# A change to a kernel

A Trainium2 kernel in raw Bass. Each change is traced through the code before it is run; then its result is given, and at the end why.

## The inputs

From the reference program:

~~~python
kernel_name = 'mk_xattn_ffn_d2_seqx_r8_52d185'
~~~

The reference program's inputs, by name, type and shape:

~~~text
x: float32 [4, 256, 256]
ctx_512: float32 [4, 256, 64]
mask_SxS2_bk1: bool [256, 256]
mask_BxS2_bf0: bool [4, 256]
L0_xattn_Wq: float32 [2048, 256]
L0_xattn_w_kc_q: float32 [16, 128, 192]
L0_xattn_w_kc_kv: float32 [16, 128, 64]
L0_xattn_W_qr: float32 [16, 192, 64]
L0_xattn_W_kr: float32 [16, 64, 64]
L0_xattn_Wo: float32 [256, 2048]
L0_ffn_w_fc: float32 [1024, 256]
L0_ffn_w_proj: float32 [256, 1024]
L1_xattn_Wq: float32 [64, 64]
L1_xattn_bq: float32 [64]
L1_xattn_Wk: float32 [64, 64]
L1_xattn_bk: float32 [64]
L1_ffn_w_router: float32 [256]
L1_ffn_b_router: float32 []
L1_ffn_norm1_w: float32 [256]
L1_ffn_wv: float32 [256, 256]
L1_ffn_bv: float32 [256]
L1_ffn_wo: float32 [256, 256]
L1_ffn_norm2_w: float32 [256]
L1_ffn_w_gate: float32 [256, 704]
L1_ffn_w_up: float32 [256, 704]
L1_ffn_w_down: float32 [704, 256]
~~~

## The kernel

This version passes the check below. Parts that the changes do not touch are left out, as marked.

~~~python
from contextlib import ExitStack
import concourse.bass as bass
from concourse import mybir
ALU = mybir.AluOpType
ACT = mybir.ActivationFunctionType
AX = mybir.AxisListType.X
F32 = mybir.dt.float32
F32R = mybir.dt.float32r
BF16 = mybir.dt.bfloat16
U16 = mybir.dt.uint16
U8 = mybir.dt.uint8
FP8 = mybir.dt.float8e4
ABSMAX = bass.bass_isa.ReduceOp.absmax
P = 128
B, S, D = 4, 256, 256
TOK = B * S
NT = TOK // P
DK = D // P
H, K, DC, DCQ, R = 16, 128, 64, 192, 64
PAIRS = H // 2
RT = 2 * DCQ // P
CH = 512
# ... lines 23 to 26 left out
HK1 = 64
FP8_MAX = 448.0
FP8_SHARED = 240.0
MASKED = -1.5e38
OUT_BANK = (0, 7, 2, 4)
PREPS = 3
WARM = 24
UNITS = 4
PROBS = UNITS
SCORE_BANK = (1, 3, 5, 6)
QK_BANK = (0, 2, 4, 5)
GATE_PAIR = (0, 1, 3, 2, 0, 1, 1, 0, 1, 0, 1, 0)
# ... lines 39 to 44 stand in the diff
MLP_BANK = (6, 7, 1, 3, 6, 7, 6, 7)
QSTEPS = 2 * RT
ALLQ = PAIRS * QSTEPS
GROUPS = 2 * PAIRS
SCALE_ROUND = GROUPS - 4
QUIET = GROUPS - 2
OWN_FIRST = (1, QUIET - 1, QUIET)
def folds_at(g):
    p = g // 2 + 2
    if p >= PAIRS:
        return (None, None)
    return ((p, 0), None) if g % 2 == 0 else ((p, 1), (p, 2))
def late_fold_at(g):
    p = (g + 1) // 2
    return p if g % 2 and 2 <= p < PAIRS else None
HALF = DCQ // 2
Q_BANK = (0, 1, 3, 4, 5, 6)
PIECE = 512
W8_PIECES = 2 * DK * FF0 // PIECE
# ... lines 64 to 80 left out
def build(nc, x, ctx_t, ctx_n, blob, const_a, const_b, wq1_t, wk1_t, attn_mask, key_mask,
          w_fc_t, w_proj_t, small, w_router, wv_t, wo, w_gate, w_up, w_down, out):
    with ExitStack() as ctx:
        def sb(name, shape, dt=F32):
            return ctx.enter_context(nc.sbuf_tensor(name, shape, dt))
        def sem(name):
            return ctx.enter_context(nc.semaphore(name))
# ... lines 88 to 91 left out
        ctxT = sb("ctxT", [P, 2, TOK])
        ktmp = sb("ktmp", [P, TOK])
        weights_only = ctx.enter_context(ExitStack())
        blobs = weights_only.enter_context(nc.sbuf_tensor("blobs", [P, NBLOB * BLOB], F32, side="right"))
# ... lines 96 to 101 left out
        wfc8 = sb("wfc8", [P, DK, FF0], BF16)
        wpr8 = sb("wpr8", [P, FT0, D], BF16)
        bf_m = sb("bf_m", [P, 2, TOK], BF16)
# ... lines 105 to 108 left out
        c_ve = sb("c_ve", [P, NT])
        c_y = sb("c_y", [P, NT])
# ... lines 111 to 121 left out
        minus_half = sb("minus_half", [P, NT])
# ... lines 123 to 139 left out
        with ExitStack() as loop_only:
            def part(name, shape, dt=F32R):
                return loop_only.enter_context(nc.sbuf_tensor(name, shape, dt))
            cT = part("cT", [P, PAIRS, TOK], F32)
            wkvo = part("wkvo", [P, PAIRS, D], F32)
            prob += [part(f"prob_{i}", [P, 2, S], F32) for i in range(1, PROBS - 1)]
            probT = [part(f"probT_{i}", [P, 2, S], F32) for i in range(2)]
            kva = part("kva", [P, NT, DC], F32)
            xnT = [part(f"xnT{i}", [P, DK, TOK]) for i in range(2)]
            w1 = [[part(f"w1_{j}_{i}", [P, DK, 2 * DCQ]) for i in range(2)] for j in range(2)]
            wqk = [part(f"wqk_{j}", [P, 2 * P], F32) for j in range(2)]
            uT = [part(f"uT_{j}", [P, CH], F32) for j in range(2)]
            rot_low = [part(f"rot_low{j}", [P, 2, CH], F32) for j in range(2)]
            rot_up = part("rot_up", [P, 2, CH], F32)
# ... lines 154 to 159 stand in the diff
        tail_all = sb("tail_all", [P, 2 * 2 * RT * CH])
        qk1 = sb("qk1", [P, NT, S])
        mbias = sb("mbias", [P, NT, S])
        wr = sb("wr", [P, D])
        with ExitStack() as attention_only:
            def early(name, shape, dt=F32):
                return attention_only.enter_context(nc.sbuf_tensor(name, shape, dt))
            relu = early("relu", [P, FT0, TOK])
            wvs = early("wvs", [P, DK, D])
            wos = early("wos", [P, DK, D])
            ctx1 = early("ctx1", [HK1, TOK])
            proj1 = early("proj1", [HK1, 2, TOK])
            mA = early("mA", [P, 2, S], U8)
            mK = early("mK", [P, B, S], U8)
            wqk1 = early("wqk1", [HK1, 2, HK1])
        weights_only.close()
        gated_hi = sb("gated_hi", [P, FT1, CH], F32R)
        gated_lo = sb("gated_lo", [P, FT1, CH], F32R)
        tail_hi = sb("tail_hi", [P, DK, CH], F32R)
        tail_lo = sb("tail_lo", [P, DK, CH], F32R)
        tailT = sb("tailT", [P, DK, TOK])
        h_rows = sb("h_rows", [P, NT, D])
        at_rows = sb("at_rows", [P, NT, D])
        tails = [tail_all[:, i * 2 * RT * CH:(i + 1) * 2 * RT * CH].rearrange("p (a r s) -> p a r s", a=2, r=RT)
# ... lines 184 to 187 left out
        h8_top = t16[:, 0:FT0 * TOK].rearrange("p (f t) -> p f t", f=FT0)
        h8_base = tail_all[:].bitcast(FP8)[:, 2 * FT0 * TOK:3 * FT0 * TOK].rearrange("p (f t) -> p f t", f=FT0)
        x8_base, x8_above, x8_below = (w.rearrange("p (t d) -> p t d", t=NT)
                                       for w in (tail_all[:].bitcast(FP8)[:, 2 * FT0 * TOK:2 * FT0 * TOK + NT * D],
                                                 bf_m[:, 0, :].bitcast(FP8), bf_m[:, 1, :].bitcast(FP8)))
        x8T = t16[:, FT0 * TOK + NT * D:FT0 * TOK + NT * D + DK * TOK].rearrange("p (k t) -> p k t", k=DK)
        h8_half = [w[:, 0:TOK].rearrange("p (f s) -> p f s", f=FT0)
                   for w in (bf_m[:, 0, :].bitcast(FP8), bf_m[:, 1, :].bitcast(FP8), prob[0][:, 0, :].bitcast(FP8))]
        wg = blobs[:, 0:DK * FF1].rearrange("p (a b) -> p a b", a=DK)
        wu = blobs[:, DK * FF1:2 * DK * FF1].rearrange("p (a b) -> p a b", a=DK)
        wvo = cb[:, 0:DK * D].rearrange("p (a b) -> p a b", a=DK)
        bvo = cb[:, DK * D:(DK + 1) * D]
        bvb = cb[:, (DK + 1) * D:(DK + 1) * D + DK * P].rearrange("p (a b) -> p a b", a=DK)
        bank = [ctx.enter_context(nc.psum_tensor(f"bank{i}", [P, 512], F32)) for i in range(8)]
        pq, pu = [bank[0], bank[7]], bank[2]
        pS, pV, last_pV = [bank[i] for i in SCORE_BANK], bank[4], [bank[1], bank[3]]
        def fold_bank(f, i):
            if f < 2:
                return bank[i] if f == 0 and i < 3 else bank[7]
# ... lines 207 to 213 left out
        d_wqk1, d_fc, d_pr, d_ffn1, d_wvo, d_out = (sem(n) for n in
                                                    ("d_wqk1", "d_fc", "d_pr", "d_ffn1", "d_wvo", "d_out"))
        dve_step, pool_step = sem("dve_step"), sem("pool_step")
        variance_ready, power_ready = sem("variance_ready"), sem("power_ready")
        ident16_ready = sem("ident16_ready")
        norm_ready, gate_done = sem("norm_ready"), sem("gate_done")
        turned = sem("turned")
        turned_copied = sem("turned_copied")
        qk_ready, qk_copied = sem("qk_ready"), sem("qk_copied")
        kv_turned, kv_ready, kva_ready = (sem(n) for n in ("kv_turned", "kv_ready", "kva_ready"))
        prep_ready, w1_high, w1_parts = sem("prep_ready"), sem("w1_high"), sem("w1_parts")
# ... lines 225 to 230 stand in the diff
        u_ready, u_copied = sem("u_ready"), sem("u_copied")
        scores_ready, max_ready, probs_ready = sem("scores_ready"), sem("max_ready"), sem("probs_ready")
        probsT_ready, probsT_copied = sem("probsT_ready"), sem("probsT_copied")
        sum_turned, normed, pv_ready, cT_copied = sem("sum_turned"), sem("normed"), sem("pv_ready"), sem("cT_copied")
        attn_ready, x1_ready = sem("attn_ready"), sem("x1_ready")
        wmax_ready, wmax_turned, wdiag_ready = sem("wmax_ready"), sem("wmax_turned"), sem("wdiag_ready")
        wmax_here, wscale_ready, wcast_ready, w8_ready = (sem(n) for n in
                                                         ("wmax_here", "wscale_ready", "wcast_ready", "w8_ready"))
        pad_ready, turned_max, cast_ready = sem("pad_ready"), sem("turned_max"), sem("cast_ready")
        everywhere = sem("everywhere")
        inv_ready, v_ready, x8_ready = sem("inv_ready"), sem("v_ready"), sem("x8_ready")
# ... lines 242 to 263 left out
        sinq = cb[:, B_SQ:B_SQ + RT * S].rearrange("p (r s) -> p r s", r=RT)
        def w_view(f, start, n, parts=2):
            return wb[f % NBLOB][:, start:start + parts * n].rearrange("p (h n) -> p h n", h=parts)
        def w1_parts_of(w, i, folded):
            heads = folded[:, 0:2 * DCQ].rearrange("p (h u n) -> p h u n", h=2, u=2)
            shared = w[:, i, 2 * P:3 * P].rearrange("p (u h n) -> p h u n", u=2, h=2)
            return ((w[:, i, 0:2 * P].rearrange("p (h u n) -> p h u n", h=2, u=2), heads[:, :, :, 0:DC]),
                    (shared, heads[:, :, :, DC:HALF]))
        def w8_piece(j):
            half, lo = j // (W8_PIECES // 2), j % (W8_PIECES // 2) * PIECE
            dst = (wfc8, wpr8)[half][:].rearrange("p a b -> p (a b)")
            return half, (wst, wst2)[half][:, lo:lo + PIECE], dst[:, lo:lo + PIECE], \
# ... lines 276 to 281 stand in the diff
            return h_rows[:, t, :]
        def atbuf(t):
            return at_rows[:, t, :]
        def res_bank(t):
            return bank[t]
        def vo_bank(i):
            return (bank[1][:, 0:D], bank[3][:, 0:D], bank[1][:, D:2 * D])[i]
        def silu(n):
            return tails[0][:, n % 2, 0, :]
        def gatedT(ft):
            return [tails[0][:, 0, 1, :], tails[0][:, 0, 2, :], tails[0][:, 1, 1, :], tails[0][:, 1, 2, :],
                    tails[1][:, 0, 0, :], tails[1][:, 0, 1, :]][ft][0:rows_of(ft), :]
        def rows_of(ft):
            return min(P, FF1 - ft * P)
        def gate_bank(n):
            return bank[2 * GATE_PAIR[n]]
        def up_bank(n):
            return bank[2 * GATE_PAIR[n] + (n % FT1 < FT1 - 1)]
        def down_bank(t):
            return bank[DOWN_BANK[t]]
        full = (FT1 - 1) * P
        wgu_parts = [(w[:, :, lo:hi], slice(to, to + hi - lo)) for w, tos in ((wg, (0, 2 * full)), (wu, (full, full + FF1)))
                     for (lo, hi), to in zip(((0, full), (full, FF1)), tos)]
        wd_parts = ((slice(0, P), slice(0, WD_CUT[0])), (slice(0, P), slice(WD_CUT[0], WD_CUT[1])),
                    (slice(0, FF1 % P), slice(WD_CUT[1], FT1)))
        block = ctx.enter_context(nc.Block())
        @block.sync
        def _(sp):
# ... lines 310 to 321 left out
            sp.dma_start(wst.rearrange("p (k f) -> p k f", k=DK),
# ... lines 323 to 326 left out
            for f in range(NBLOB, PAIRS):
# ... lines 328 to 334 left out
            sp.wait_ge(outer_ready, PAIRS)
            sp.dma_start(wg, w_gate.rearrange("(k p) f -> p k f", p=P)).then_inc(d_gate, 16)
            sp.dma_start(wu, w_up.rearrange("(k p) f -> p k f", p=P)).then_inc(d_gate, 16)
            sp.wait_ge(scores_ready, UNITS * GROUPS)
# ... lines 339 to 342 left out
            sp.dma_start(mK[:].rearrange("p b s -> p (b s)"),
                         key_mask.rearrange("(o b) s -> o (b s)", o=1).to_broadcast([P, TOK])).then_inc(d_mask, 16)
# ... lines 345 to 353 left out
        def _(pool):
# ... lines 355 to 359 left out
            def power(n, a, b, o):
                pool.wait_ge(variance_ready, n)
                pool.tensor_tensor(o, a, b, ALU.pow).then_inc(power_ready, 1)
            pool.memset(ones, 1.0).then_inc(ones_ready, 1)
            in_order(pool.memset(minus_half[:], -0.5))
            pool.memset(cast[:], 0.0)
            for i in range(2):
                power(i + 1, c_ve[:, 4 * i:4 * i + 4], minus_half[:, 4 * i:4 * i + 4], c_y[:, 4 * i:4 * i + 4])
# ... lines 368 to 382 left out
            kt = bf_m[:].rearrange("p a t -> p (a t)").bitcast(F32)[:, 0:NT * DC].rearrange("p (b a d) -> p b a d", b=B, a=2)
            cx = ctxn.rearrange("p (b a) d -> p b a d", b=B)
            kv_rows = kva[:]
            ka = kv_rows.rearrange("p (b a) d -> p b a d", b=B)
# ... lines 387 to 389 left out
            for a in range(2):
                pool.tensor_tensor(ka[:, :, a, :], cx[:, :, a, :], cosn[:, a, :].unsqueeze(1).to_broadcast([P, B, DC]),
                                   ALU.mult)
                for lo, other in ((0, hd), (hd, 0)):
                    ins = pool.tensor_tensor(kt[:, :, a, lo:lo + hd], cx[:, :, a, other:other + hd],
                                             sinn[:, a, lo:lo + hd].unsqueeze(1).to_broadcast([P, B, hd]), ALU.mult)
# ... lines 396 to 403 left out
            for g in range(GROUPS):
                n = g + 2
                norm_probs(UNITS * g)
                norm_probs(UNITS * g + 1)
                norm_probs(UNITS * g + 2)
                if n < GROUPS:
                    join(n, 0)
                norm_probs(UNITS * g + 3)
                if n < GROUPS:
                    join(n, 1)
                    join(n, 2)
            pool.wait_ge(d_small, 16)
            pool.wait_ge(rot_ready, ALLQ)
            for k in range(DK):
# ... lines 418 to 423 stand in the diff
            def mask_rows(b):
                mb = mbias[:, 2 * b:2 * b + 2, :]
                kb = ktmp[:, b * S:(b + 1) * S].unsqueeze(1).to_broadcast([P, 2, S])
                if b < 2:
                    in_order(pool.tensor_scalar(mb, mA[:], MASKED, None, ALU.mult))
# ... lines 429 to 439 stand in the diff
                w, cols = wgu_parts[i]
                pool.wait_ge(wgu_rounded, n + 1)
                pool.tensor_tensor(wgu_rest[:, :, cols], w, wgu_high[:, :, cols].bitcast(F32), ALU.subtract)\
                    .then_inc(wgu_low, 1)
            def powers(n, gr, a, o):
                lo, hi = gr * NT // 2, (gr + 1) * NT // 2
                power(n, a[:, lo:hi], minus_half[:, lo:hi], o[:, lo:hi])
            def shifted_tiles(gr):
                pool.wait_ge(vo_copied, 3)
                for t in range(gr * NT // 2, (gr + 1) * NT // 2):
                    pool.wait_ge(norm_ready, NT + t + 1)
                    pool.tensor_tensor(atbuf(t), xn[:, t, :], bvo, ALU.add).then_inc(shifted_ready, 1)
            powers(4, 0, c_ve, c_y)
            powers(5, 0, c_ve, c_y)
            powers(6, 0, c_q, c_y1)
            shifted_tiles(0)
            powers(7, 0, c_ve, c_y)
            powers(8, 1, c_ve, c_y)
            powers(9, 1, c_ve, c_y)
            powers(10, 1, c_q, c_y1)
            shifted_tiles(1)
            powers(11, 1, c_ve, c_y)
# ... lines 462 to 467 left out
        def _(act):
            def turned_copy(first, dst, done, parts):
                for n, i in enumerate(parts):
                    act.wait_ge(turned, first + n + 1)
                    act.copy(dst[:, i % 2, (i // 2) * CH:(i // 2 + 1) * CH], bank[4 + i][:]).then_inc(done, 1)
            def fold_copy(f, i):
# ... lines 474 to 478 left out
                if i < 2:
                    for to, src in w1_parts_of(w1[f % 2][0], i, pW):
                        ins = act.copy(to, src)
                    ins.then_inc(w1_high, 1)
                elif i == 2:
                    act.copy(wqk[f % 2][:], pW[:, 0:2 * P]).then_inc(wqk_ready, 1)
                else:
                    act.copy(wkvo[:, f, :], pW[:, 0:D]).then_inc(wkvo_ready, 1)
            fold_copy(0, 0)
            fold_copy(0, 1)
            turned_copy(0, xnT[0], turned_high, (0, 1))
# ... lines 490 to 494 left out
            turned_copy(2, xnT[0], turned_high, (2, 3))
            def u_copy(n):
                act.wait_ge(u_ready, 2 * (n + 1))
                if n >= 2:
                    act.wait_ge(scores_ready, UNITS * (n - 1))
                act.copy(uT[n % 2][:], pu[:]).then_inc(u_copied, 1)
            fold_copy(0, 3)
            fold_copy(1, 0)
            for i in range(2):
                act.wait_ge(kv_turned, i + 1)
                act.copy(ktmp[:, i * CH:(i + 1) * CH], bank[i][:]).then_inc(kv_ready, 1)
# ... lines 506 to 520 left out
            def turned_probs(n):
                act.wait_ge(probsT_ready, n + 1)
                if n >= UNITS:
                    act.wait_ge(pv_ready, n // UNITS)
                act.copy(probT[n % UNITS][:].rearrange("p a s -> p (a s)"), pS[n % UNITS][:]).then_inc(probsT_copied, 1)
            def context_copy(g):
                act.wait_ge(pv_ready, g + 1)
                act.copy(cT[:, g // 2, g % 2 * CH:(g % 2 + 1) * CH], pV[:]).then_inc(cT_copied, 1)
            def last_context_copy(a):
                act.wait_ge(pv_ready, GROUPS + a)
                at = CH + a * S
                act.copy(cT[:, PAIRS - 1, at:at + S], last_pV[a][:, 0:S]).then_inc(cT_copied, 1)
            def wd_round(i):
# ... lines 534 to 539 stand in the diff
                if j >= 4:
                    act.wait_ge(w8_ready, j - 3)
                act.activation(step, src, ACT.Abs, scale=wsi20[:, half:half + 1])
                act.activation(src, src, ACT.Copy, scale=wsi[:, half:half + 1]).then_inc(wcast_ready, 1)
            for g in range(QUIET):
                n = UNITS * g
                if late_fold_at(g) is not None:
                    fold_copy(late_fold_at(g), 3)
                if g:
                    context_copy(g - 1)
                exponentials(n)
                exponentials(n + 1)
                exponentials(n + 2)
                u_copy(g + 1)
                exponentials(n + 3)
                turned_probs(n)
                turned_probs(n + 1)
                first, second = folds_at(g)
                if first is not None:
                    fold_copy(*first)
                turned_probs(n + 2)
                turned_probs(n + 3)
                if second is not None:
# ... lines 563 to 584 stand in the diff
            exponentials(n)
            exponentials(n + 1)
            exponentials(n + 2)
            turned_probs(n)
            exponentials(n + 3)
            turned_probs(n + 1)
            turned_probs(n + 2)
            turned_probs(n + 3)
            last_context_copy(0)
            last_context_copy(1)
            def round_gate(i):
                act.wait_ge(d_gate, 32)
                w, cols = wgu_parts[i]
                act.copy(wgu_high[:, :, cols], w).then_inc(wgu_rounded, 1)
            def qk_copy(b):
                act.wait_ge(qk_ready, 4 + b + 1)
                act.activation(qk1[:, 2 * b:2 * b + 2, :].rearrange("p a s -> p (a s)"), bank[QK_BANK[b]][:], ACT.Copy,
                               scale=float(HK1) ** -0.5).then_inc(qk_copied, 1)
            def x8T_copies(c):
                act.wait_ge(x8T_ready, c + 1)
                for k in range(DK):
                    act.copy(x8T[:, k, c * CH:(c + 1) * CH],
                             bank[4 + 2 * c + k][:]).then_inc(x8T_copied, 1)
            def z_square(n):
                c, ft = n // FT0, n % FT0
                act.wait_ge(z_copied, n + 1)
                r = relu[:, ft, c * CH:(c + 1) * CH]
                act.activation(r, r, ACT.Square).then_inc(z2_ready, 1)
            act.wait_ge(d_mask, 32)
            for b in range(2, B):
                act.activation(mbias[:, 2 * b:2 * b + 2, :], mA[:], ACT.Copy, scale=MASKED).then_inc(mask_scaled, 1)
            act.wait_ge(d_small, 16)
            for i in range(2):
                for c in range(2):
                    n = 2 * i + c
                    act.wait_ge(qk_ready, n + 1)
                    act.activation(proj1[:, i, c * CH:(c + 1) * CH], bank[4 + n][0:HK1, :], ACT.Identity,
# ... lines 622 to 637 left out
            act.copy(bvo, vo_bank(2)).then_inc(vo_copied, 1)
# ... lines 639 to 650 left out
            act.wait_ge(w8_ready, W8_PIECES)
# ... lines 652 to 672 left out
            def tail_copy(c):
                for k in range(DK):
                    act.wait_ge(turned, 6 + 4 * c + k + 1)
                    act.activation(tail_hi[:, k, :], bank[4 + 2 * c + k][:], ACT.Copy,
# ... lines 677 to 694 left out
            def high_part(n):
# ... lines 696 to 699 left out
                act.copy(gated_hi[0:rows_of(ft), ft, :], gatedT(ft)).then_inc(gated_high, 1)
# ... lines 701 to 732 left out
        def _(dve):
# ... lines 734 to 738 left out
            def newton(n, o, lo=0, hi=NT, of=(c_ve, c_y)):
# ... lines 740 to 745 left out
            def aggregate(n, lo=0, hi=NT):
# ... lines 747 to 749 left out
                dve.tensor_scalar(c_ve[:, lo:hi], mv[:, lo:hi, 1], 1e-5, None, ALU.add).then_inc(variance_ready, 1)
                dve.wait_ge(variance_ready, n)
            def normalise(t):
                return dve.tensor_scalar(xn[:, t, :], xs[:, t, :], mv[:, t, 0:1], rstd[:, t:t + 1],
                                         ALU.subtract, ALU.mult)
            def w1_low(f, i):
                dve.wait_ge(w1_high, 2 * f + i + 1)
                for (to, src), (high, _) in zip(w1_parts_of(w1[f % 2][1], i, fold_bank(f, i)),
                                                w1_parts_of(w1[f % 2][0], i, fold_bank(f, i))):
                    ins = dve.tensor_tensor(to, src, high.bitcast(F32), ALU.subtract)
                ins.then_inc(w1_parts, 1)
            def turned_low(i):
                dst = (i % 2, slice((i // 2) * CH, (i // 2 + 1) * CH))
                dve.wait_ge(turned_high, i + 1)
                dve.tensor_tensor(xnT[1][:, dst[0], dst[1]], bank[4 + i][:], xnT[0][:, dst[0], dst[1]].bitcast(F32),
                                  ALU.subtract).then_inc(turned_copied, 1)
# ... lines 766 to 773 left out
            def rope_straight(m):
                n, r = m // RT, m % RT
                dve.wait_ge(q_ready, m + 1)
                src = q_bank(m)
                if r == 0 and n >= 2:
                    dve.wait_ge(u_ready, 2 * (n - 2) + 1)
                if r < 2 and n:
                    dve.wait_ge(joined, RT * (n - 1) + r + 1)
                if r == 2 and n >= 2:
                    dve.wait_ge(u_ready, 2 * (n - 1))
# ... lines 784 to 824 left out
            def x1_tiles(i):
                t = 2 * i
                dve.wait_ge(attn_ready, i + 1)
                dve.tensor_tensor(xs[:, t:t + 2, :].rearrange("p t d -> p (t d)"), bank[OUT_BANK[i]][:],
# ... lines 829 to 834 left out
            def wd_part(i):
                p, k = wd_parts[i]
                dve.wait_ge(wd_rounded, i + 1)
                dve.tensor_tensor(wd_rest[p, k, :], wd[p, k, :], wd_high[p, k, :].bitcast(F32),
                                  ALU.subtract).then_inc(wd_low, 1)
# ... lines 840 to 846 left out
                dve.wait_ge(probs_ready, n + 1)
                dve.reciprocal(rinv[:, n % PROBS, :], rsum[:, n % PROBS, :]).then_inc(sum_turned, 1)
            def weight_largest(i):
                dve.wait_ge((d_fc, d_pr)[i], 16)
                if i == 0:
                    dve.wait_ge(kva_ready, 1)
                dve.tensor_reduce(pad[:, i:i + 1], (wst, wst2)[i], AX, ALU.max, apply_absolute_value=True)\
                    .then_inc(wmax_ready, 1)
            def w8_round(j):
                _, src, dst, step = w8_piece(j)
                dve.wait_ge(wcast_ready, j + 1)
                in_order(dve.scalar_tensor_tensor(out=src, in0=step, scalar=1.5 * 2.0 ** 14, in1=src,
# ... lines 859 to 864 stand in the diff
                largest_score(n)
                largest_score(n + 1)
                largest_score(n + 2)
                inverse_sum(n)
                largest_score(n + 3)
                rope_straight(m)
                inverse_sum(n + 1)
                rope_crossed(m, 0)
                inverse_sum(n + 2)
                rope_crossed(m, DC)
                rope_straight(m + 1)
                inverse_sum(n + 3)
# ... lines 877 to 880 left out
                if g == SCALE_ROUND:
                    dve.wait_ge(wmax_turned, 1)
                    in_order(dve.tensor_reduce(wcol[:], pu[:, 0:P], AX, ALU.max))
                    dve.tensor_scalar(wdiag[:], ident[:, 0:2], wcol[:], None, ALU.mult).then_inc(wdiag_ready, 1)
                if g == SCALE_ROUND + 1:
                    dve.wait_ge(wmax_here, 1)
                    in_order(dve.tensor_scalar(ws[:], pu[:, P:P + 2], 1.0 / FP8_MAX, 1e-6, ALU.mult, ALU.max))
                    in_order(dve.reciprocal(wsi[:], ws[:]))
                    dve.tensor_scalar(wsi20[:], wsi[:], 2.0 ** 20, None, ALU.mult).then_inc(wscale_ready, 1)
                rope(m + 2)
                if g in LARGEST_ROUNDS:
# ... lines 892 to 908 stand in the diff
            largest_score(n + 1)
            largest_score(n + 2)
            inverse_sum(n)
            largest_score(n + 3)
            inverse_sum(n + 1)
            inverse_sum(n + 2)
            inverse_sum(n + 3)
            x1_tiles(0)
            x1_tiles(1)
            in_order(x1_tiles(B - 2))
            for t in range(NT - 2):
                dve.bn_aggr(mv[:, t, :], stats[:, t, :])
            dve.wait_ge(attn_ready, B)
            dve.tensor_tensor(xs[:, NT - 2:NT, :].rearrange("p t d -> p (t d)"), bank[OUT_BANK[B - 1]][:],
                              xs[:, NT - 2:NT, :].rearrange("p t d -> p (t d)"), ALU.add).then_inc(x1_ready, 1)
            dve.wait_ge(x1_ready, B)
# ... lines 925 to 930 left out
            dve.tensor_scalar(c_ve[:], mv[:, :, 1], 1e-5, None, ALU.add).then_inc(variance_ready, 1)
# ... lines 932 to 936 left out
            dve.tensor_tensor(spread[:, 0, :], spread[:, 0, :], mean, ALU.subtract)
            in_order(dve.tensor_tensor(spread[:, 1, :], mean, spread[:, 1, :], ALU.subtract))
# ... lines 939 to 944 left out
            in_order(dve.tensor_reduce(sc[:, 4:5], bank[0][:, 0:P], AX, ALU.max))
            dve.tensor_scalar(cast[:, 0:1], sc[:, 4:5], FP8_MAX * 1e-6, row0, ALU.max, ALU.mult).then_inc(cast_ready, 1)
            dve.wait_ge(everywhere, 1)
            in_order(dve.tensor_scalar(sc[:, 2:3], bank[2][:, 0:1], 1.0 / FP8_MAX, None, ALU.mult))
            in_order(dve.reciprocal(sc[:, 3:4], sc[:, 2:3]))
            dve.wait_ge(w8_ready, W8_PIECES)
# ... lines 951 to 957 left out
            for i in range(NT // 2):
                if i:
                    dve.wait_ge(v_ready, 2 * i)
                two = slice(2 * i, 2 * i + 2)
# ... lines 962 to 965 left out
                dve.tensor_scalar(x8_below[:, two, :], xn[:, two, :], 0.5, -FP8_SHARED / 2, ALU.mult, ALU.min,
                                  saturate=False).then_inc(x8_ready, 1)
            for n in range(2 * FT0):
                c, ft = n // FT0, n % FT0
                dve.wait_ge(z_ready, n + 1)
                dve.tensor_scalar(relu[:, ft, c * CH:(c + 1) * CH], bank[n % 4][:], 0.0, 0.0, ALU.max, ALU.max,
# ... lines 972 to 979 left out
            in_order(dve.tensor_reduce(sc[:, 4:5], bank[1][:, 0:P], AX, ALU.max))
# ... lines 981 to 990 left out
            dve.tensor_copy(sc[:, 0:3], bank[3][:, 0:3]).then_inc(hscale_ready, 1)
            dve.wait_ge(hscale_ready, 1)
            def x2_tile(t):
                dve.wait_ge(mlp_ready, t + 1)
                dve.scalar_tensor_tensor(out=xs[:, t, :], in0=bank[MLP_BANK[t]][:, 0:D], scalar=sc[:, 2:3],
# ... lines 996 to 1000 left out
            def gate_scores(gr):
                for t in range(*groups[gr]):
                    dve.scalar_tensor_tensor(out=xn[:, t, :], in0=xs[:, t, :], scalar=mv[:, t, 0:1], in1=qk1[:, t, :],
                                             op0=ALU.subtract, op1=ALU.mult).then_inc(gate_done, 1)
# ... lines 1005 to 1022 left out
            def x3_statistics(gr):
# ... lines 1024 to 1029 left out
                in_order(dve.reciprocal(c_q[:, lo:hi], c_ve[:, lo:hi]))
# ... lines 1031 to 1042 left out
            def h_square(gr):
                lo, hi = groups[gr]
                dve.wait_ge(ssq_ready, hi)
                dve.tensor_scalar(c_ve[:, lo:hi], ssq[:, lo:hi], 1.0 / D, 1e-6, ALU.mult,
# ... lines 1047 to 1100 left out
            def tail_lows(c):
                for k in range(DK):
                    dve.wait_ge(tail_high, 2 * c + k + 1)
                    dve.scalar_tensor_tensor(out=tail_lo[:, k, :], in0=bank[4 + 2 * c + k][:],
                                             scalar=sm[:, M_N2 + k:M_N2 + k + 1], in1=tail_hi[:, k, :].bitcast(F32),
                                             op0=ALU.mult, op1=ALU.subtract).then_inc(tail_low, 1)
# ... lines 1107 to 1120 left out
            def low_part(n):
# ... lines 1122 to 1124 left out
                dve.tensor_tensor(gated_lo[0:m, ft, :], gatedT(ft), gated_hi[0:m, ft, :].bitcast(F32),
                                  ALU.subtract).then_inc(gated_low, 1)
# ... lines 1127 to 1199 left out
        def _(pe):
            def turn(n, src, ready, per, parts):
                for i in parts:
                    c, k = i // 2, i % 2
                    for t in range(4):
                        if k == 0:
                            pe.wait_ge(ready, per + 4 * c + t + 1)
                        ins = pe.transpose(bank[4 + i][:, t * P:(t + 1) * P], src(4 * c + t)[:, k * P:(k + 1) * P], ident)
                    ins.then_inc(turned, 1)
            def product(o, a, b, start, stop):
                pe.matmul(o, a[0], b[0], start=start, stop=False)
                pe.matmul(o, a[0], b[1], start=False, stop=False)
                return pe.matmul(o, a[1], b[0], start=False, stop=stop)
            def prep(f, i):
# ... lines 1214 to 1221 left out
                elif i == 0:
                    if f == 1:
                        pe.wait_ge(wkvo_ready, 1)
# ... lines 1225 to 1242 left out
                elif i == 2:
                    blob_f = wb[f % NBLOB]
                    for r, (lo, hi) in enumerate(((0, DC), (DC, P), (0, P))):
                        at = 0 if r < 2 else P
                        ins = pe.matmul(pW[:, at + lo:at + hi], blob_f[:, C_QR + r * P:C_QR + (r + 1) * P],
# ... lines 1248 to 1255 left out
            def turn_keys():
                pe.wait_ge(kva_ready, 1)
                pe.wait_ge(rot_ready, 2)
                for t in range(NT):
                    for h in range(2):
                        ins = pe.matmul(bank[t // 4][h * DC:(h + 1) * DC, t % 4 * P:(t % 4 + 1) * P], kva[:, t, :], ident,
# ... lines 1262 to 1264 left out
            def latent_q(m):
# ... lines 1266 to 1270 left out
                if m > QSTEPS + 1:
                    pe.wait_ge(rot_ready, m - 1)
                    if m % RT == 0 and late_fold_at(m // RT - 2) is not None:
                        pe.wait_ge(wkvo_ready, late_fold_at(m // RT - 2) + 1)
                elif m == QSTEPS + 1:
                    pe.wait_ge(wkvo_ready, 2)
                elif m == QSTEPS:
                    pe.wait_ge(kv_ready, 1)
                w, x = w1[f % 2], xnT
                for i in range(6):
                    k, (a, b) = i // 3, ((0, 0), (0, 1), (1, 0))[i % 3]
                    ins = pe.matmul(q_bank(m)[:], w[a][:, k, r * P:(r + 1) * P], x[b][:, k, c * CH:(c + 1) * CH],
                                    start=(i == 0), stop=(i == 5))
                ins.then_inc(q_ready, 1)
            def latent_u(n, shared):
# ... lines 1286 to 1288 left out
                if shared:
                    pe.matmul(pu[:], wqk[f % 2][:, P:2 * P], rz[:, 0, :], start=False, stop=True).then_inc(u_ready, 1)
# ... lines 1291 to 1294 left out
                if 2 <= n < GROUPS - 2:
# ... lines 1296 to 1299 left out
                elif n == GROUPS - 2:
                    pe.wait_ge(wdiag_ready, 1)
                elif n == GROUPS - 1:
# ... lines 1303 to 1306 left out
                ins.then_inc(u_ready, 1)
            def scores(g, a):
                b = (2 * g + a) % B
# ... lines 1310 to 1314 left out
                for st in range(2):
                    at = a * S + st * P
                    for h in range(2):
                        lo, hi = h * DC, (h + 1) * DC
                        ins = pe.matmul(pS[2 * a + h][:, st * S:(st + 1) * S], uT[g % 2][lo:hi, at:at + P],
# ... lines 1320 to 1329 left out
            def context_of(g, a, o):
                b = (2 * g + a) % B
# ... lines 1332 to 1336 left out
            def contexts(g):
                if g == 0:
                    pe.wait_ge(kva_ready, 1)
                    pe.wait_ge(rot_ready, QSTEPS)
                else:
                    pe.wait_ge(cT_copied, g)
                pe.wait_ge(probsT_copied, UNITS * g + 2)
                context_of(g, 0, pV[:, 0:S])
                pe.wait_ge(probsT_copied, UNITS * (g + 1))
                context_of(g, 1, pV[:, S:2 * S]).then_inc(pv_ready, 1)
            def last_contexts():
                pe.wait_ge(probs_ready, UNITS * GROUPS)
# ... lines 1349 to 1357 stand in the diff
                    pe.wait_ge(cT_copied, 2 * (PAIRS - 1) - 1 + t // B)
                if n == 0:
                    pe.wait_ge(rot_ready, ALLQ)
                    pe.wait_ge(wkvo_ready, PAIRS)
                if f == 0 and t == 4:
# ... lines 1363 to 1373 stand in the diff
                pe.matmul(bank[7][:, 0:P], ones, ones, start=True, stop=True)
            prep(0, 0)
            prep(0, 1)
            pe.wait_ge(d_id, 16)
            turn(0, lambda t: xn[:, t, :], norm_ready, 0, (0, 1))
            latent_q(0)
            latent_q(1)
            prep(0, 2)
            turn(0, lambda t: xn[:, t, :], norm_ready, 0, (2, 3))
            latent_q(2)
            prep(0, 3)
# ... lines 1385 to 1393 left out
            def small_tiles(g):
# ... lines 1395 to 1400 left out
                if g + 1 < GROUPS and g not in OWN_FIRST:
# ... lines 1402 to 1459 left out
            ahead(50, NT * (PAIRS - 1))
            project_last(B - 1)
            pe.wait_ge(x1_ready, B)
            def keep_busy(n, spare, w=CH):
                for _ in range(n):
                    pe.matmul(bank[spare][:, 0:w], ident16[:], wfc8[:, 0, 0:w], start=True, stop=True)
            def turn_largest(n):
                pe.wait_ge(pad_ready, n)
                pe.transpose(bank[n - 1][:, 0:P], pad, ident).then_inc(turned_max, 1)
            def largest_everywhere(n, w):
                pe.wait_ge(cast_ready, n)
                pe.matmul(bank[n + 1][:, 0:w], ones, cast[:, 0:w], start=True, stop=True).then_inc(everywhere, 1)
            def turn_x8(i):
                pe.wait_ge(x8_ready, i + 1)
                for t in (2 * i, 2 * i + 1):
                    for k in range(DK):
                        o = bank[4 + 2 * (t // 4) + k][:, t % 4 * P:(t % 4 + 1) * P]
                        cols = slice(k * P, (k + 1) * P)
                        pe.matmul(o, x8_base[:, t, cols], ident16[:], start=True, stop=False)
                        pe.matmul(o, x8_above[:, t, cols], twice16[:], start=False, stop=False)
                        ins = pe.matmul(o, x8_below[:, t, cols], twice16[:], start=False, stop=True)
                if i % 2:
                    ins.then_inc(x8T_ready, 1)
            def qk_scores(b):
                for a in range(2):
                    t = 2 * b + a
                    ins = pe.matmul(bank[QK_BANK[b]][:, a * S:(a + 1) * S], proj1[:, 0, t * P:(t + 1) * P],
                                    proj1[:, 1, b * S:(b + 1) * S], start=True, stop=True)
                ins.then_inc(qk_ready, 1)
            def expand(n):
# ... lines 1490 to 1494 left out
                for k in range(DK):
                    ins = pe.matmul(bank[n % 4][:], wfc8[:, k, ft * P:(ft + 1) * P],
                                    x8T[:, k, c * CH:(c + 1) * CH], start=(k == 0), stop=(k == DK - 1))
# ... lines 1498 to 1500 left out
            for i in range(2):
                for c in range(2):
                    pe.matmul(bank[4 + 2 * i + c][0:HK1, :], wqk1[:, i, :], ctx1[:, c * CH:(c + 1) * CH],
                              start=True, stop=True).then_inc(qk_ready, 1)
            pe.wait_ge(d_wvo, 32)
            def value_out(m):
                for k in range(DK):
                    ins = pe.matmul(vo_bank(m), wvs[:, k, m * P:(m + 1) * P], wos[:, k, :],
                                    start=(k == 0), stop=(k == DK - 1))
# ... lines 1510 to 1516 left out
            for k in range(DK):
                ins = pe.matmul(vo_bank(2), bvb[:, k, :], wos[:, k, :], start=(k == 0), stop=(k == DK - 1))
            ins.then_inc(vo_ready, 1)
            pe.wait_ge(w8_ready, W8_PIECES)
# ... lines 1521 to 1544 left out
            def contract(t):
                o = bank[MLP_BANK[t]][:, 0:D]
                if t >= 4:
                    pe.wait_ge(x2_ready, t - 3 if t < 6 else t - 1)
                for part, ready in ((h8_base, h8_ready), (h8_top, top_ready)):
                    pe.wait_ge(ready, t + 1)
                    for ft in range(FT0):
                        ins = pe.matmul(o, part[:, ft, t * P:(t + 1) * P], wpr8[:, ft, :],
                                        start=(part is h8_base and ft == 0), stop=(part is h8_top and ft == FT0 - 1))
# ... lines 1554 to 1556 left out
            def attend(c):
                pe.wait_ge(turned_copied, 6 + 2 * c)
                for t in range(4 * c, 4 * c + 4):
                    for k in range(DK):
                        ins = pe.matmul(res_bank(t)[:, 0:D], tailT[:, k, t * P:(t + 1) * P], wvo[:, k, :],
                                        start=(k == 0), stop=(k == DK - 1))
# ... lines 1563 to 1581 left out
            def gate_outs(n):
                ft = n % FT1
                if ft == FT1 - 1:
                    return ((gate_bank(n)[:], slice(2 * full, 2 * full + P)),)
                return ((gate_bank(n)[:], slice(ft * P, (ft + 1) * P)),
                        (up_bank(n)[:], slice(full + ft * P, full + (ft + 1) * P)))
            def gate_high(n):
# ... lines 1589 to 1593 left out
                for o, cols in gate_outs(n):
                    for k in range(DK):
                        pe.wait_ge(tail_high, 2 * c + k + 1)
                        pe.matmul(o, wgu_high[:, k, cols], tail_hi[:, k, :], start=(k == 0), stop=False)
                        pe.matmul(o, wgu_rest[:, k, cols], tail_hi[:, k, :], start=False, stop=False)
            def gate_low(n):
                c = n // FT1
                for o, cols in gate_outs(n):
                    for k in range(DK):
                        pe.wait_ge(tail_low, 2 * c + k + 1)
                        ins = pe.matmul(o, wgu_high[:, k, cols], tail_lo[:, k, :], start=False, stop=(k == DK - 1))
                ins.then_inc(gate_ready, 1)
            def down(t, fts):
                for ft in fts:
                    m = rows_of(ft)
                    pe.wait_ge(gated_low, FT1 * (t // 4) + ft + 1)
                    pe.wait_ge(wd_low, [ft < cut for cut in WD_CUT].index(True) + 1)
                    ins = product(down_bank(t)[:, 0:D], (gated_hi[0:m, ft, (t % 4) * P:(t % 4 + 1) * P],
# ... lines 1612 to 1661 left out
def kernel(x, ctx_512, mask_SxS2_bk1, mask_BxS2_bf0, L0_xattn_Wq, L0_xattn_w_kc_q, L0_xattn_w_kc_kv,
# ... lines 1663 to 1669 left out
    by_col = a(ctx_512).reshape(TOK, DC).T
    def paired(w):
        return w.reshape(PAIRS, 2, w.shape[1], w.shape[2]).transpose(0, 2, 1, 3).reshape(PAIRS, w.shape[1], -1)
    wq = paired(a(L0_xattn_Wq).reshape(H, K, D))
    wo_t = paired(a(L0_xattn_Wo).T.reshape(H, K, D))
    def diagonal(w):
        heads = w.reshape(PAIRS, 2, w.shape[1], w.shape[2])
        o = np.zeros((PAIRS, 2, w.shape[1], 2, w.shape[2]), np.float32)
        for h in range(2):
            o[:, h, :, h, :] = heads[:, h]
        return o.reshape(PAIRS, 2 * w.shape[1], 2 * w.shape[2])
# ... lines 1681 to 1686 left out
    small[:, M_N1:M_N1 + 2] = a(L1_ffn_norm1_w).reshape(DK, P).T
    small[:, M_N2:M_N2 + 2] = a(L1_ffn_norm2_w).reshape(DK, P).T
    small[:, M_BV:M_BV + 2] = a(L1_ffn_bv).reshape(DK, P).T
# ... lines 1690 to 1693 left out
    arrays = {
        "x": a(x).reshape(TOK, D), "ctx_t": by_col, "ctx_n": a(ctx_512).reshape(TOK, DC), "blob": blob,
# ... lines 1696 to 1704 left out
    out = nc.dram_tensor("out", (TOK, D), F32, kind="ExternalOutput").ap()
    build(nc, **args, out=out)
    r = run_bass_kernel_spmd(nc, [{f"in_{name}": v for name, v in arrays.items()}], core_ids=[0])
    return r.results[0]["out"].reshape(B, S, D)
~~~

## The check

Each version is built for the chip and then run in the instruction-level simulator with its race detector on. The run must end, and the outputs must be finite and agree with the reference within bounds. A version can fail by a data race, a semaphore race, a deadlock, NaN or inf, wrong values, a read of memory that it has not written, or a refusal by the build. The simulator fills memory that was never written with NaN and refuses most reads of bytes that still belong to an earlier tile.

## Change 1, to the kernel above

~~~diff
--- before.py
+++ after.py
@@ -39,6 +39,8 @@
 GATED_FIRST = (0, 0, 0, 0, 1, 2, 6, 5, 7, 8, 9, 10)
 WD_CUT = (3, FT1 - 1, FT1)
 WD_ROUNDS = (7, 9, 11)
+WK_CUT = (4, 7)
+WK_ROUNDS = (10, 12)
 LARGEST_ROUNDS = (1, 3)
 DOWN_BANK = (4, 5, 0, 1, 4, 5, 6, 7)
 GATE_ROUNDS = (1, 0, 2, 3)
@@ -154,6 +156,13 @@
             rot_z = [part(f"rot_z{j}", [P, 2, CH], F32) for j in range(2)]
             prob += [part(f"prob_{PROBS - 1}", [P, 2, S], F32)]
             probT += [part(f"probT_{i}", [P, 2, S], F32) for i in range(2, UNITS)]
+            part("apart", [P, 3 * D], F32)
+            wkvo_high = part("wkvo_high", [P, PAIRS - 1, D])
+        with ExitStack() as rest_only:
+            cT_rests = rest_only.enter_context(nc.sbuf_tensor("cT_rests", [P, PAIRS, TOK], F32R))
+            wkvo_rests = rest_only.enter_context(nc.sbuf_tensor("wkvo_rests", [P, PAIRS, D], F32R))
+            rest_only.enter_context(nc.sbuf_tensor("between", [P, 11 * TOK], F32))
+            cT_more = rest_only.enter_context(nc.sbuf_tensor("cT_more", [P, 2, CH], F32R))
         ctxn = prob[PROBS - 1][:].rearrange("p a s -> p (a s)").rearrange("p (t d) -> p t d", t=NT)
         wgu_high = sb("wgu_high", [P, DK, 2 * FF1], F32R)
         wgu_rest = sb("wgu_rest", [P, DK, 2 * FF1], F32R)
@@ -225,6 +234,8 @@
         outer_ready = sem("outer_ready")
         wqk_ready = sem("wqk_ready")
         wkvo_ready = sem("wkvo_ready")
+        wkvo_rounded, wkvo_low, cT_rounded, cT_low = (sem(n) for n in
+                                                      ("wkvo_rounded", "wkvo_low", "cT_rounded", "cT_low"))
         turned_high = sem("turned_high")
         rot_ready, joined = sem("rot_ready"), sem("joined")
         ctx1_here, q_ready = sem("ctx1_here"), sem("q_ready")
@@ -276,6 +287,11 @@
                 bf_m[:].rearrange("p a t -> p (a t)")[:, j % 4 * PIECE:(j % 4 + 1) * PIECE]
         def q_bank(m):
             return bank[Q_BANK[m]] if m < QSTEPS else pq[m % 2]
+        cT_high = [xnT[i][:, k, c * CH:(c + 1) * CH] for i in range(2) for k in range(DK) for c in range(2)]
+        cT_high += [w1[j][i][:].rearrange("p a b -> p (a b)")[:, 0:CH] for j in range(2) for i in range(2)]
+        cT_high += [cT_more[:, r, :] for r in range(2)]
+        def wk_part(i):
+            return slice(WK_CUT[i - 1] if i else 0, WK_CUT[i])
         def rots(n):
             return rot_low[n % 2][:], rot_up[:], rot_z[n % 2][:]
         def hbuf(t):
@@ -418,6 +434,8 @@
                 in_order(pool.memset(bvb[:, k, :], 1.0))
                 ins = pool.tensor_scalar(bvb[:, k, :], bvb[:, k, :], sm[:, M_BV + k:M_BV + k + 1], None, ALU.mult)
             ins.then_inc(bvb_ready, 1)
+            power(3, c_ve[:], minus_half[:], c_y[:])
+            pool.wait_ge(x8_ready, NT // 2)
             pool.wait_ge(d_mask, 32)
             in_order(pool.tensor_scalar(ktmp[:].rearrange("p (b s) -> p b s", b=B), mK[:], MASKED, None,
                                         ALU.mult))
@@ -429,11 +447,7 @@
                 else:
                     pool.wait_ge(mask_scaled, b - 1)
                 return pool.tensor_tensor(mb, mb, kb, ALU.add)
-            for b in range(2):
-                mask_rows(b)
-            power(3, c_ve[:], minus_half[:], c_y[:])
-            pool.wait_ge(x8_ready, NT // 2)
-            for b in range(2, B):
+            for b in range(B):
                 ins = mask_rows(b)
             ins.then_inc(mbias_ready, 1)
             for n, i in enumerate(GATE_ROUNDS):
@@ -534,6 +548,14 @@
                 act.wait_ge(d_ffn1, 32)
                 p, k = wd_parts[i]
                 act.copy(wd_high[p, k, :], wd[p, k, :]).then_inc(wd_rounded, 1)
+            def wkvo_round(i):
+                act.wait_ge(wkvo_ready, WK_CUT[i])
+                act.copy(wkvo_high[:, wk_part(i), :], wkvo[:, wk_part(i), :]).then_inc(wkvo_rounded, 1)
+            def cT_round(f, c):
+                act.wait_ge(q_ready, ALLQ)
+                act.wait_ge(u_ready, 2 * (GROUPS - 2) + 1)
+                act.wait_ge(cT_copied, 2 * f + c + 1)
+                act.copy(cT_high[c * (PAIRS - 1) + f], cT[:, f, c * CH:(c + 1) * CH]).then_inc(cT_rounded, 1)
             def w8_cast(j):
                 half, src, _, step = w8_piece(j)
                 act.wait_ge(wscale_ready, 1)
@@ -563,22 +585,29 @@
                     fold_copy(*second)
                 if g in WD_ROUNDS:
                     wd_round(WD_ROUNDS.index(g))
+                if g in WK_ROUNDS:
+                    wkvo_round(WK_ROUNDS.index(g))
             n = UNITS * QUIET
             context_copy(QUIET - 1)
+            for f in range(PAIRS - 1):
+                cT_round(f, 0)
             exponentials(n)
             exponentials(n + 1)
-            w8_cast(0)
             exponentials(n + 2)
             u_copy(QUIET + 1)
             turned_probs(n)
             exponentials(n + 3)
-            w8_cast(1)
+            cT_round(0, 1)
             turned_probs(n + 1)
-            w8_cast(2)
+            cT_round(1, 1)
+            cT_round(2, 1)
             turned_probs(n + 2)
-            w8_cast(3)
+            cT_round(3, 1)
+            cT_round(4, 1)
             turned_probs(n + 3)
-            for j in range(4, W8_PIECES):
+            cT_round(5, 1)
+            cT_round(6, 1)
+            for j in range(W8_PIECES):
                 w8_cast(j)
             n = UNITS * (QUIET + 1)
             context_copy(QUIET)
@@ -859,6 +888,15 @@
                                                   op0=ALU.max, op1=ALU.subtract))
                 dve.scalar_tensor_tensor(out=dst, in0=step, scalar=1.5 * 2.0 ** 14, in1=src,
                                          op0=ALU.max, op1=ALU.subtract).then_inc(w8_ready, 1)
+            def wkvo_rest(i):
+                dve.wait_ge(wkvo_rounded, i + 1)
+                dve.tensor_tensor(wkvo_rests[:, wk_part(i), :], wkvo[:, wk_part(i), :], wkvo_high[:, wk_part(i), :].bitcast(F32),
+                                  ALU.subtract).then_inc(wkvo_low, 1)
+            def cT_rest(f, c):
+                dve.wait_ge(cT_rounded, c * (PAIRS - 1) + f + 1)
+                cols = slice(c * CH, (c + 1) * CH)
+                dve.tensor_tensor(cT_rests[:, f, cols], cT[:, f, cols], cT_high[c * (PAIRS - 1) + f].bitcast(F32),
+                                  ALU.subtract).then_inc(cT_low, 1)
             for g in range(QUIET):
                 n, m = UNITS * g, RT * (g + 2)
                 first, second = folds_at(g)
@@ -892,17 +930,22 @@
                     weight_largest(LARGEST_ROUNDS.index(g))
                 if g in WD_ROUNDS:
                     wd_part(WD_ROUNDS.index(g))
+                if g in WK_ROUNDS:
+                    wkvo_rest(WK_ROUNDS.index(g))
             n = UNITS * QUIET
+            for f in range(PAIRS - 1):
+                cT_rest(f, 0)
             largest_score(n)
             largest_score(n + 1)
             largest_score(n + 2)
             inverse_sum(n)
             largest_score(n + 3)
             inverse_sum(n + 1)
-            w8_round(0)
             inverse_sum(n + 2)
             inverse_sum(n + 3)
-            for j in range(1, W8_PIECES):
+            for f in range(PAIRS - 1):
+                cT_rest(f, 1)
+            for j in range(W8_PIECES):
                 w8_round(j)
             n = UNITS * (QUIET + 1)
             largest_score(n)
@@ -1349,9 +1392,10 @@
                 for a in range(2):
                     pe.wait_ge(probsT_copied, UNITS * (GROUPS - 1) + 2 * a + 2)
                     context_of(GROUPS - 1, a, last_pV[a][:, 0:S]).then_inc(pv_ready, 1)
-            def project(t, f):
-                return pe.matmul(bank[OUT_BANK[t // 2]][:, t % 2 * D:(t % 2 + 1) * D], cT[:, f, t * P:(t + 1) * P],
-                                 wkvo[:, f, :], start=(f == 0 and t % 2 == 0), stop=(f == PAIRS - 1 and t % 2 == 1))
+            def project(t):
+                return pe.matmul(bank[OUT_BANK[t // 2]][:, t % 2 * D:(t % 2 + 1) * D],
+                                 cT[:, PAIRS - 1, t * P:(t + 1) * P], wkvo[:, PAIRS - 1, :], start=False,
+                                 stop=(t % 2 == 1))
             def project_ahead(n):
                 t, f = n // (PAIRS - 1), n % (PAIRS - 1)
                 if f == 0:
@@ -1363,11 +1407,17 @@
                     pe.wait_ge(u_copied, GROUPS)
                 if f == 0 and t == 6:
                     pe.wait_ge(cT_copied, 2 * PAIRS - 1)
-                project(t, f)
+                if t == 0:
+                    pe.wait_ge(wkvo_low, 1 + (f >= WK_CUT[0]))
+                c, at = t // B, t % B * P
+                pe.wait_ge(cT_low, c * (PAIRS - 1) + f + 1)
+                product(bank[OUT_BANK[t // 2]][:, t % 2 * D:(t % 2 + 1) * D],
+                        (cT_high[c * (PAIRS - 1) + f][:, at:at + P], cT_rests[:, f, t * P:(t + 1) * P]),
+                        (wkvo_high[:, f, :], wkvo_rests[:, f, :]), f == 0 and t % 2 == 0, False)
             def project_last(i):
                 pe.wait_ge(cT_copied, 2 * PAIRS - 1 + max(i - 1, 0))
                 for t in (2 * i, 2 * i + 1):
-                    ins = project(t, PAIRS - 1)
+                    ins = project(t)
                 ins.then_inc(attn_ready, 1)
             pe.wait_ge(ones_ready, 1)
             for _ in range(WARM):
~~~

### Trace

1. Hunks in order.
- Constants `WK_CUT = (4, 7)` and `WK_ROUNDS = (10, 12)`.
- SBUF: `apart` (3 KiB per partition) and `wkvo_high` (7 KiB) join `loop_only`. A new `rest_only` stack holds `cT_rests`, `wkvo_rests`, `between` and `cT_more`.
- Four semaphores: `wkvo_rounded`, `wkvo_low`, `cT_rounded`, `cT_low`.
- `cT_high`: 14 views over `xnT`, `w1` and `cT_more`.
- Pool: `power(3)` and the `x8_ready` wait move ahead of all mask work, and `mask_rows(0..1)` moves behind them.
- ACT: `wkvo_round` and `cT_round` added, w8 casts delayed.
- DVE: `wkvo_rest` and `cT_rest` added, w8 rounds delayed.
- PE: `project_ahead` becomes three F32R products; `project` keeps only pair 7.

2. Does `rest_only` alias what it should? It opens after `loop_only` closes, so it starts at the same base. Offsets of `loop_only` in KiB: `cT` 0-32, `wkvo` 32-40, `prob_1`/`prob_2` 40-44, `probT_0`/`probT_1` 44-48, `kva` 48-50, `xnT0` 50-58, `xnT1` 58-66, four `w1` of 3 KiB 66-78, `wqk` 78-80, `uT` 80-84, `rot_low0` 84-88, `rot_low1` 88-92, `rot_up` 92-96, `rot_z` 96-104, `prob_3` 104-106, `probT_2`/`probT_3` 106-110, `apart` 110-113, `wkvo_high` 113-120. In `rest_only`, `cT_rests` is 0-32, `wkvo_rests` 32-40, `between` 11*1024*4 = 44 KiB at 40-84, and `cT_more` 84-88. So the rests lie exactly over `cT` and `wkvo`, and `cT_more` exactly over `rot_low0`.

3. Is the in-place subtraction sound? `cT_rest` writes `cT_rests[:, f, cols]` from `cT[:, f, cols]` at identical addresses, element by element, and a `tensor_tensor` has no 2-port split (the Trainium skill on VectorE perf modes), so no half overtakes the other. ACT's read of `cT` in `cT_round` completes first through `dve.wait_ge(cT_rounded, c * (PAIRS - 1) + f + 1)`. Pair 7 is never overwritten, since f stops at 6, and `project` reads only `PAIRS - 1`.

4. Counts. `cT_high` has 8 + 4 + 2 = 14 entries; its index is c*7+f, 0 to 13. ACT rounds c=0, f=0..6, then c=1, f=0..6, so the increments follow the indices. First PE trip: n=0 waits `cT_low` 1. Middle: t=4, f=0 waits 8. Last: t=7, f=6 waits 14, the total. `wkvo_low`: f=0 waits 1, f=4 waits 2.

5. Are the homes of `cT_high` dead? `act.wait_ge(q_ready, ALLQ)` is 48, every latent q matmul, so `xnT` and `w1` are read out. `rot_low0` belongs to even n, last 14. `u_ready` 2*14+1 = 29 matches the existing release rule `u_ready, 2 * (n - 2) + 1` for the low part, and `u_copy(14)` in round 13 already waited for 30. This closes.

6. `wkvo_round(0)` at g=10 needs `wkvo_ready` 4; `late_fold_at(9)` = 5 has given 6. At g=12 it needs 7; `late_fold_at(11)` = 6 gives 7. Both follow in ACT's own order. DVE does `wkvo_rest` after `wkvo_rounded`, so the in-place write is ordered.

7. Does later memory run into the new data? `FF1` is 704 if the slice `2*full+P` ends the weights, so `wgu_high` is 0-11, `wgu_rest` 11-22, `tail_all` 22-46, `qk1` 46-54, `mbias` 54-62, `wr` 62-63, and `relu` 63-95 with `FT0` = 8. Then `wvs` and `wos` reach 99, `ctx1` 103, `proj1` 111, and `mA`, `mK`, `wqk1` 113. `apart` is therefore the pad that keeps early DMA targets off `wkvo_high`.

8. `mbias` rows b=0,1 (54-58) cover `cT_high[2]` and `[3]`. The moved `pool.wait_ge(x8_ready, NT // 2)` puts those writes after DVE's `x1_ready` B, hence after all projections. Rows b=2,3 (58-62) cover `cT_high[4]` and `[5]`, written by ACT after `last_context_copy(1)`, that is `pv_ready` 17. PE reads them in items up to n=26. Matmuls complete in program order, so this is ordered if items to 26 are issued before the last contexts. Only `ahead(50, ...)` is printed at the end; the earlier calls are left out.

9. `wr` (62-63) covers part of `cT_high[6]`, read by items 6, 13, 20 and 27. Its DMA is in omitted lines of the sync block. If it waited only for `scores_ready` 64, it could meet any of those reads that PE issues after the last scores. The deciding line is not printed.

10. `relu` and `qk1` are written after PE work that follows `pe.wait_ge(x1_ready, B)`, so they are later than the products. `at_rows` over `wkvo_high` is later still.

11. Deadlock? ACT's c=0 rounds wait on q 47, which DVE's `rope(m + 2)` of round 13 also consumes before `largest_score(56)`, so PE must produce it without ACT's round 14. DVE's c=0 rests wait on ACT work placed before `exponentials(56)`, behind `context_copy(13)`, which was already there. The c=1 roundings are spread: 8 after `exponentials(59)`, 10 after `turned_probs(57)`, 12 after 58, 14 after 59. If PE asked for item 28 onward before issuing those transposes, a cycle would form. The old guard of t=4, `u_copied` 16, holds these items past the middle of round 14; exact positions are left out.

12. Delayed w8 work: ACT casts all pieces after `cT_round(6, 1)`, and `w8_cast(4)` waits `w8_ready` 1. DVE reaches `w8_round(0)` after `cT_rounded` 14, already issued. Pool: `power(3)` waits on DVE's third variance, and DVE needs no mask before x8. ACT needs only the DMA, so no cycle closes.

13. Accumulation: `start` is true only at f=0 with t even, on the first of three matmuls. The odd tile then finds cleared bits in its columns and overwrites, as the PSUM page of the Trainium skill states. Pair 7 adds with `start=False`. The operands `cT_high`, `cT_rests`, `wkvo_high` and `wkvo_rests` are all written as F32R. The term rest times rest is dropped, which is tiny.

14. Space: the left peak beside `blobs` rises from 113 to 120 KiB over the base. The base and the blob sizes are left out, so no total can be formed.

15. No printed line yields a fault. The riskiest new access is the reuse of `xnT` for `cT_high` under `mbias`, closed for Pool by `pool.wait_ge(x8_ready, NT // 2)`. Among the remaining doubts are the omitted `wr` DMA and the placement of items 28 onward, a race and a deadlock respectively. A pass is forecast with moderate confidence.

Verdict before the run: it passes the check (chance of passing: 62 in 100).

### Result

The version passed the check.

## Why change 1 passed

A near version failed with a data race:

~~~text
RaceCondition: Single-core race (core 0)
WRITE(wkvo_rests) without proper synchronization with prior op READ(rot_up) which is Pool instruction #100, but this WRITE is only synchronized with Pool instructions through #99.
Prior Instruction I-293 :  PL TensorTensor wait:S[rot_ready]>=38 out=[dt.float32@rot_low0_set+512:[[1024, 128], [1, 512]]] in=[dt.float32@rot_low0_set+512:[[1024, 128], [1, 512]], dt.float32@rot_up_set+512:[[1024, 128], [1, 512]]] op=AluOpType.add  update:S[joined]++1
[cut]
~~~

From that version to this one (the hunks that bear on the fault; 3 others are left out):

~~~diff
--- before.py
+++ after.py
@@ -157,6 +157,11 @@
             prob += [part(f"prob_{PROBS - 1}", [P, 2, S], F32)]
             probT += [part(f"probT_{i}", [P, 2, S], F32) for i in range(2, UNITS)]
+            part("apart", [P, 3 * D], F32)
             wkvo_high = part("wkvo_high", [P, PAIRS - 1, D])
-            cT_more = part("cT_more", [P, 2, CH])
+        with ExitStack() as rest_only:
+            cT_rests = rest_only.enter_context(nc.sbuf_tensor("cT_rests", [P, PAIRS, TOK], F32R))
+            wkvo_rests = rest_only.enter_context(nc.sbuf_tensor("wkvo_rests", [P, PAIRS, D], F32R))
+            rest_only.enter_context(nc.sbuf_tensor("between", [P, 11 * TOK], F32))
+            cT_more = rest_only.enter_context(nc.sbuf_tensor("cT_more", [P, 2, CH], F32R))
         ctxn = prob[PROBS - 1][:].rearrange("p a s -> p (a s)").rearrange("p (t d) -> p t d", t=NT)
         wgu_high = sb("wgu_high", [P, DK, 2 * FF1], F32R)
@@ -166,7 +171,4 @@
         mbias = sb("mbias", [P, NT, S])
         wr = sb("wr", [P, D])
-        with ExitStack() as rest_only:
-            cT_rests = rest_only.enter_context(nc.sbuf_tensor("cT_rests", [P, PAIRS, TOK], F32R))
-            wkvo_rests = rest_only.enter_context(nc.sbuf_tensor("wkvo_rests", [P, PAIRS, D], F32R))
         with ExitStack() as attention_only:
             def early(name, shape, dt=F32):
~~~

The easiest break is the address of the rests. `wkvo_rest(0)` runs on DVE at the end of round 10 (`WK_ROUNDS = (10, 12)`), while Pool's joins still use the rotation buffers.

This version opens `rest_only` straight after `loop_only`. `cT_rests` (0-32 KiB) lies exactly over `cT`, and `wkvo_rests` (32-40 KiB) over `wkvo`. Each subtraction overwrites only the elements it reads. `dve.wait_ge(wkvo_rounded, i + 1)` places it after ACT's read.

The near version allocated both after `wr`. With `FF1` = 704, an inferred value, that puts `wkvo_rests` at 95-103 KiB, over the end of `rot_up` (92-96) and most of `rot_z` (96-104). The message names this pair: WRITE(wkvo_rests) against Pool's READ(rot_up), `wait:S[rot_ready]>=38`. That value fits a join of n=12, which Pool issues in round 10. DVE was ordered only through Pool #99, and the read is #100.

The deciding rule comes from the message: a write needs an ordering with every earlier read of its bytes on another engine.

Of the diff between versions, the first two hunks move the rests. `between` (44 KiB) then puts `cT_more` over `rot_low0`. That buffer is free: `u_copy(14)` has already waited for `u_ready` 30 when `cT_round` asks for 29.

The trace in hindsight. The forecast was right. Step 2 decided it, with the in-place argument of step 3. The trace never stated that the rotation buffers are still live in rounds 10 and 12, the hazard the near run shows.

One number is loose: step 11 says the rounds "wait on q 47". The wait is `act.wait_ge(q_ready, ALLQ)`, value 48; 47 is the index of the last step.

Steps 7 to 9 rest on an inferred `FF1` and `FT0`. Step 8 (items to 26 before the last contexts), step 9 (the `wr` DMA) and step 11 (items from 28 on) rest on left-out lines. The pass settles these for the simulator: no race and no deadlock was reported. Nothing was run on a chip.

To carry over. When a new buffer is overlaid on a loop's memory and written during the loop, add up its offset and check which old buffers under it are still read or written in those rounds; placing it exactly over its own source leaves only the source's writers and readers to order.
